# A change to a kernel

A Trainium2 kernel in raw Bass. Each change is traced through the code before it is run; then its result is given, and at the end why.

## The kernel

This version passes the check below. Parts that the changes do not touch are left out, as marked.

~~~python
from contextlib import ExitStack, contextmanager
import numpy as np
import concourse.bass as bass
from concourse import mybir
F32 = mybir.dt.float32
BF16 = mybir.dt.bfloat16
U32 = mybir.dt.uint32
F32R = mybir.dt.float32r
ALU = mybir.AluOpType
ACT = mybir.ActivationFunctionType
AX = mybir.AxisListType
P = 128
# ... lines 13 to 117 left out
def moe_stage(nc, g, name, w_up, w_down, gate_w, n_exp, gated, shared, loaded, prefetch=None):
# ... lines 119 to 149 left out
    with st.block() as block:
# ... lines 151 to 229 left out
        def _(v):
# ... lines 231 to 248 left out
            def choose(c):
# ... lines 250 to 252 left out
                for row, top, one in ((logit, top1, one1), (t2, top2, one2)):
# ... lines 254 to 261 left out
                    if one is one1:
                        link.then(v.scalar_tensor_tensor(t2[:], one1[:], -3.0e38, logit[:], ALU.mult, ALU.add))
                link.then(v.tensor_tensor(diff[:], top1[:], top2[:], ALU.subtract))
            def weigh(c):
# ... lines 266 to 270 left out
                assert link.at == GATE_OPS, link.at
# ... lines 272 to 485 left out
def linear_stage(nc, g, name, w, tables, q_scale, floor, loaded):
    st = Stage(nc, name)
    f = Front(st, g)
    rope = tables is not None
# ... lines 490 to 504 left out
    with st.block() as block:
        @block.vector
        def _(v):
# ... lines 508 to 512 left out
            def body(b, last):
# ... lines 514 to 557 left out
                assert m.at == PER, m.at
# ... lines 559 to 645 left out
class Fp4:
# ... lines 647 to 674 left out
    def round(self, v, r, rows=P, nb=None):
# ... lines 676 to 683 left out
        assert m.at == self.VEC_OPS
# ... lines 685 to 900 left out
class Steps:
# ... lines 902 to 907 left out
    def done(self, name, ins):
        assert self.names[self.k] == name, (self.names[self.k], name)
# ... lines 910 to 1033 left out
                                   start=(t == 0), stop=(t == CT - 1), skip_group_check=True)
                mm.then_inc(s_vup, 1)
                if not last:
                    f.turn(pe, c + 1, 1 - u, xn2)
            over_chunks(pe, body)
        @block.scalar
        def _(a):
            a.sem_inc(f.s_copied, 1)
            for s in s_first:
                a.sem_inc(s, 1)
            gain, bias = affine or (1.0, 0.0)
            for sem, n in loaded:
                a.wait_ge(sem, n)
            f.copy(a, 0, 0, gain, bias)
            def body(c, u, last):
                a.wait_ge(s_stored[u], (c - u) * 16 + 32)
                for side, b in enumerate(("bq", "bk")):
                    a.wait_ge(s_up[side], c + 1)
                    a.wait_ge(s_rest[side], c + 1)
                    a.activation(full[:, side, :], bank[side][:], ACT.Identity, bias=w[b])
                    a.activation(parts[:, u, side, 0, :], bank[side][:], ACT.Identity, bias=w[b]).then_inc(s_first[side], 1)
                if not last:
                    a.wait_ge(s_vup, c + 1)
                    f.copy(a, c + 1, 1 - u, gain, bias)
                for side in range(2):
                    a.wait_ge(s_rest[side], c + 2)
                    a.activation(parts[:, u, side, 1, :], rest[:, u, side, :], ACT.Copy).then_inc(s_second[side], 1)
            over_chunks(a, body)
PAIRS = [(0, 0), (0, 1), (1, 0), (1, 1), (0, 2), (2, 0)]
QK_ROWS = HD * len(PAIRS)
GH = 4
GROUPS = HEADS // GH
TPB = SEQ // P
def core_stage(nc, g, name, causal, q_parts, k_parts, m_dram, k_sb, values, att):
    st = Stage(nc, name)
    ROWS = QK_ROWS + 3
    NG = BATCH * GROUPS
    q_sb = st.sb("q_sb", [P, GROUPS, GH, SEQ], BF16)
    pr = st.sb("pr", [P, 2, 2, 2, CW])
    vals = st.sb("vals", [P, 2, TPB, GH, 32])
    oT = st.sb("oT", [P, 2, CW])
    mx = st.sb("mx", [P, GH * TPB, 2])
    mrow = st.sb("mrow", [P, GH * TPB])
    left = st.sb("left", [GH * TPB, P])
    nm = st.sb("nm", [GH * TPB, 3, P], BF16)
    rec = st.sb("rec", [P, 2, CT, GH])
    one = [st.ps(f"one{i}") for i in range(3)]
    two = [st.ps(f"two{i}", (P, 2, CW)) for i in range(2)]
    ps_o = st.ps("ps_o")
    tiles = []
    for h in range(GH):
        for qt in range(TPB):
            keys = (qt + 1) * P if causal else SEQ
            for kc in range(-(-keys // CW)):
                width = min(CW, keys - kc * CW)
                tiles.append((h, qt, kc, width, width - P if causal and (kc + 1) * CW >= keys else None))
    steps = []
    for c in range(2):
        for j in range((c + 1) * CT if causal else TPB):
            steps.append((c, j, max(0, j * P - c * CW) if causal else 0, causal and j >= c * CT))
    N1, N2 = len(tiles), len(steps)
    assert N2 % 2 == 0
    ends = [max(k for k, s in enumerate(steps) if s[0] == c) for c in range(2)]
    HEAD = N1 // 2
    def banked(events, before):
        uses, out = [], []
        for what, k, ahead in events:
            bank = None
            if what in ("first", "maxima", "out"):
                bank = len(uses) % len(one)
                for used in uses[-len(one):][:1] if len(uses) >= len(one) else before:
                    out.append(("free_" + used[0], *used[1:], bank))
                uses.append((what, k, ahead))
            out.append((what, k, ahead, bank))
        return out
    def plan(firsts, second, more):
        fill = []
        for ahead, ks in firsts:
            fill += [("first", k, ahead) for k in ks]
            if ks[-1] == N1 - 1:
# ... lines 1114 to 1124 stand in the diff
        for k in range(2, N2 + 2):
            for hp in range(2):
                if k < N2 or more:
                    events.append((f"second{hp}", k % N2, k // N2))
                slot()
            if k <= N2 or more:
                events.append(("weigh", (k - 1) % N2, (k - 1) // N2))
            if k - 1 in ends:
                moved = ends.index(k - 1)
                events.append(("move", moved, 0))
                slot(), slot()
            else:
                slot()
                if moved is not None:
# ... lines 1139 to 1145 stand in the diff
        def group(b, hq, firsts, before, second=True, more=1):
            for what, k, ahead, bank in banked(plan(firsts, second, more), before):
                emit(what, k, *after(b, hq, ahead), bank)
        group(0, 0, [(0, whole), (1, head)], [], False, 0)
        steady = [("first", HEAD - 1, 1), ("out", 1, -1)]
        with eng.Fori(0, BATCH - 1) as b:
            for hq in range(GROUPS):
                group(b, hq, [(1, tail), (2, head)], steady)
        for hq in range(GROUPS):
            left = GROUPS - 1 - hq
            group(BATCH - 1, hq, [(1, tail), (2, head)][:min(left, 2)], steady if left else [("maxima", 0, 0), ("out", 1, -1)], True, min(left, 1))
    (s_first, s_read, s_row, s_neg, s_mst, s_mld, s_second, s_exp, s_weighed, s_moved, s_turned, s_normed, s_rec, s_vals,
     s_zero, s_ones, s_low) = (
        st.sem(n) for n in ("first", "first_read", "row", "neg", "m_stored", "m_loaded", "second", "exp", "weighed", "moved",
                            "turned", "normed", "recip", "vals", "zero", "ones", "low"))
    s_loaded = [st.sem(f"loaded{i}") for i in range(GROUPS)]
    LOADS = 16 * (2 * len(PAIRS) + 1)
    def after(b, hq, n):
        return b + (hq + n) // GROUPS, (hq + n) % GROUPS
    with st.block() as block:
        @block.sync
        def _(sp):
            sp.sem_inc(s_mst, 16)
            sp.wait_ge(s_ones, 1)
            sp.wait_ge(s_zero, 1)
            def load(b, hq):
                sp.wait_ge(s_second, (b * GROUPS + hq + 1) * 2 * N2)
                for side, (dst, src) in enumerate(((q_sb, q_parts), (k_sb, k_parts))):
                    for r, pair in enumerate(PAIRS):
                        rows = src[pair[side], hq * GH * HD:(hq + 1) * GH * HD, bass.ds(b * SEQ, SEQ)]
                        sp.dma_start(dst[r * HD:(r + 1) * HD, hq], rows.rearrange("(h d) t -> d h t", d=HD)).then_inc(s_loaded[hq], 16)
                sp.dma_start(q_sb[QK_ROWS:ROWS, hq], q_sb[ROWS:ROWS + 3, hq]).then_inc(s_loaded[hq], 16)
            def maxima(b, hq):
                n = b * GROUPS + hq
                sp.wait_ge(s_neg, (n + 1) * 3)
                sp.dma_start(m_dram[bass.ds(n, 1)].rearrange("o j (r q) -> r (o j) q", q=P), nm[:]).then_inc(s_mst, 16)
                sp.wait_ge(s_mst, (n + 2) * 16)
                sp.dma_start(q_sb[QK_ROWS:ROWS, hq].rearrange("j h t -> j (h t)"),
                             m_dram[bass.ds(n, 1)].rearrange("o j n -> (o j) n")).then_inc(s_mld, 16)
            load(0, 0)
            load(0, 1)
            load(0, 2)
            maxima(0, 0)
            with sp.Fori(0, BATCH - 1) as b:
                for hq in range(GROUPS):
                    load(*after(b, hq, 3))
                    maxima(*after(b, hq, 1))
            for hq in range(GROUPS):
                if hq < GROUPS - 3:
                    load(BATCH - 1, hq + 3)
                if hq < GROUPS - 1:
                    maxima(BATCH - 1, hq + 1)
        @block.gpsimd
        def _(p):
            p.memset(q_sb[:], 0.0).then_inc(s_zero, 1)
            p.memset(vals[:], 0.0).then_inc(s_zero, 1)
            p.wait_ge(s_zero, 2)
            def copy(b, hq):
                p.wait_ge(s_weighed, (b * GROUPS + hq + 1) * N2)
                p.tensor_copy(vals[:, hq % 2, :, :, 0:HD + 1],
                              values[:, bass.ds(b * TPB, TPB), hq * GH:(hq + 1) * GH, :]).then_inc(s_vals, 1)
            with p.Fori(0, BATCH) as b:
                for hq in range(GROUPS):
                    copy(b, hq)
        @block.tensor
        def _(pe):
            pe.sem_inc(s_second, 8 * N2)
            pe.sem_inc(s_weighed, 2 * N2)
            pe.sem_inc(s_turned, 2)
            def emit(what, k, b, hq, bank):
                n = b * GROUPS + hq
                if what == "free_first":
                    pe.wait_ge(s_read, n * (N1 + 2) + k + 3)
                elif what == "free_maxima":
                    pe.wait_ge(s_read, (n + 1) * (N1 + 2) + 2)
                elif what == "free_out":
                    pe.wait_ge(s_normed, 2 * n + k + 2)
                elif what == "first":
                    h, qt, kc, width, mask = tiles[k]
                    if k == 0:
                        pe.wait_ge(s_loaded[hq], (b + 1) * LOADS)
                    mm = pe.matmul(one[bank][:, 0:width], q_sb[:, hq, h, qt * P:(qt + 1) * P],
                                   k_sb[:, hq, h, kc * CW:kc * CW + width], start=True, stop=mask is None)
                    if mask is not None:
# ... lines 1230 to 1234 left out
                elif what in ("second0", "second1"):
# ... lines 1236 to 1239 left out
                    pe.wait_ge(s_exp, (n * N2 + k) * 2 + hp + 1)
# ... lines 1241 to 1247 left out
                elif what == "weigh":
                    c, j, off, _ = steps[k]
                    pe.wait_ge(s_exp, (n * N2 + k) * 2 + 4)
# ... lines 1251 to 1265 left out
        def _(a):
            a.sem_inc(s_exp, 2)
            a.sem_inc(s_moved, 1)
            def emit(what, k, b, hq, bank):
                n = b * GROUPS + hq
                if what in ("second0", "second1"):
                    off, hp = steps[k][2], int(what[-1])
                    a.wait_ge(s_second, 8 * N2 + (n * N2 + k) * 2 + hp + 1)
                    a.wait_ge(s_weighed, n * N2 + k - 1 + 2 * N2)
                    a.activation(pr[:, k % 2, hp, :, off:CW], two[hp][:, :, off:CW], ACT.Exp, scale=HD ** -0.5).then_inc(s_exp, 1)
                elif what == "move":
                    a.wait_ge(s_weighed, 2 * N2 + n * N2 + ends[k] + 1)
# ... lines 1278 to 1281 left out
        def _(v):
# ... lines 1283 to 1287 left out
            def emit(what, k, b, hq, bank):
                n = b * GROUPS + hq
                base = n * (N1 + 2)
# ... lines 1291 to 1294 left out
                elif what == "rows":
                    v.wait_ge(s_read, base + N1 + 2)
                    v.tensor_reduce(mrow[:], mx[:], AX.X, ALU.max).then_inc(s_row, 1)
                elif what == "maxima":
                    v.wait_ge(s_first, base + N1 + 2)
# ... lines 1300 to 1304 left out
                    v.wait_ge(s_read, base + N1 + 4)
# ... lines 1306 to 1574 left out
def build(nc, d, out, parts=None):
    g = Globals()
    with ExitStack() as stack:
# ... lines 1578 to 1619 left out
        assert at + P <= 12800
# ... lines 1621 to 1641 left out
        assert at1 + 6 * P + 2 <= 9224
# ... lines 1643 to 1681 left out
        todo = range(12) if parts is None else parts
# ... lines 1683 to 1781 left out
~~~

## The check

Each version is built for the chip and then run in the instruction-level simulator with its race detector on. The run must end, and the outputs must be finite and agree with the reference within bounds. A version can fail by a data race, a semaphore race, a deadlock, NaN or inf, wrong values, a read of memory that it has not written, or a refusal by the build. The simulator fills memory that was never written with NaN and refuses most reads of bytes that still belong to an earlier tile. The race detector takes semaphore waits and drains, with what follows from them, as order. Queue order serves between TensorE's matmuls and transposes, except in the row-tile case below; on another engine it does not order a compute instruction's write after an earlier compute instruction's read, whatever the distance. It also counts as data races, when nothing orders them, two engines on one PSUM bank and 32-partition quadrant, reads included; two matmuls from different row tiles of one tiling mode into one bank and quadrant; and two Pool instructions in which different Q7 cores both read or both write the same 16 partitions, the cores being counted from each operand's start partition. A wait on an engine's compute instruction covers its earlier compute instructions. Most reads of SBUF or PSUM bytes last written under another tensor's name are refused, padding included.

## Change 1, to the kernel above

~~~diff
--- before.py
+++ after.py
@@ -1114,11 +1114,11 @@
                 fill += [("rows", 0, ahead), None, None, ("maxima", 0, ahead)]
         if not second:
             return [e for e in fill if e] + [(f"second{hp}", k, more) for k in range(2) for hp in range(2)] + [("weigh", 0, more)]
-        total, slots, events = len(fill), 4 * N2, []
+        total, slots, events = len(fill), 0, []
         def slot():
             nonlocal slots
-            n = -(-len(fill) // slots)
-            slots -= 1
+            slots += 1
+            n = slots * total // (4 * N2) - (total - len(fill))
             events.extend(e for e in fill[:n] if e)
             del fill[:n]
         moved = None
@@ -1139,7 +1139,7 @@
                     events.append(("out", moved, 0))
                     moved = None
                 slot()
-        assert moved is None and not fill, total
+        assert moved is None and not fill
         return events
     def over_groups(eng, emit):
         whole, head, tail = range(N1), range(HEAD), range(HEAD, N1)
~~~

### Trace

1. The diff, hunk by hunk.
 - Hunk 1: `total, slots, events = len(fill), 0, []`. `slots` now counts up.
 - Hunk 1, `slot()`: the batch becomes `slots * total // (4 * N2) - (total - len(fill))`, where it was `ceil(len(fill) / slots)`. It moves the `first`, `rows` and `maxima` events among `second`, `weigh`, `move` and `out`. That order drives PE, ACT and DVE, and the rotation over the three `one` banks.
 - Hunk 2: the assert loses only its message. No buffer, shape or semaphore is added.

2. Does the fill drain? The loop `for k in range(2, N2 + 2)` makes N2 trips. Each calls `slot()` twice for `hp`, then either `slot(), slot()` or two single calls: 4 per trip, 4*N2 in all. At the last call `4*N2*total // (4*N2) = total`, so everything left comes out. `total - len(fill)` counts consumed entries, Nones included. With `fill` empty (last group) n = 0. `assert moved is None and not fill` holds, so the builder's check closes.

3. Sizes. `SEQ` and `CW` are not printed. With two 512-column chunks and P = 128, TPB = 8, CT = 4. Non-causal: N1 = 64, N2 = 16, 64 slots. Causal: N1 = 48, N2 = 12, 48 slots. These are illustrative; step 6 does not depend on them.

4. Steady plan, firsts `[(1, tail), (2, head)]`, non-causal: total = 32 + 4 + 32 = 68. `maxima` is entry 36, released at the first s with `s*68//64 >= 36`, s = 34, in trip k = 10. The next group's `("second0", 0, 1)` comes from `(f"second{hp}", k % N2, k // N2)` at k = N2 = 16, after 56 slots. So `maxima` of n+1 precedes `second` of n+1 by 22 slots. Causal: total 52, entry 28 leaves at slot 26, and `second` of n+1 follows slot 40. Order kept.

5. Do the banks still rotate safely? `banked` recomputes a `free_` event before each use, from the event three uses back, or from `before` for the first three. In steady plans `before` names the last head `first` and the previous `out`. The new last slot may put that `first` after `out`, but both are waited for by `n * (N1 + 2) + k + 3` on `s_read` and `2 * n + k + 2` on `s_normed`. Each engine receives the same list. No conflict is shown here.

6. Epilogue, left = 1 (`hq = GROUPS - 2`, b = BATCH-1). `[(1, tail), (2, head)][:min(left, 2)]` leaves only `(1, tail)`, while `more = min(left, 1) = 1`. Thus `fill` is the tail, `rows`, None, None, `maxima`, with `maxima` last. Its release needs `slots * total // (4*N2) == total`, true only at slots = 4*N2, the very last call, for any sizes. Non-causal: total 36; slot 63 gives 63*36//64 = 35, slot 64 gives 36. Yet `second0` and `second1` for the next group are appended at k = N2 and k = N2+1, before it. The old formula released one entry per slot here and had `maxima` out at slot 36, against `second` of n+1 after slot 56.

7. Does `second` of n+1 need that `maxima`? Its matmul consumes `q_sb` rows `QK_ROWS:ROWS`, which sync fills in `maxima(b, hq)` with the DMA that increments `s_mld`. That DMA follows `sp.wait_ge(s_mst, (n + 2) * 16)` and `sp.wait_ge(s_neg, (n + 1) * 3)`. `s_neg` comes from DVE's handling of the maxima, behind `v.wait_ge(s_first, base + N1 + 2)`, which counts all N1 firsts plus the two PE maxima operations. PE's wait inside `second` is among left-out lines; `s_mld` is declared and incremented once per group and no printed engine waits on it, so its consumer is the reader of those rows.

8. Following the cycle: PE's in-order stream reaches `second0` for group GROUPS-1 and waits for `s_mld`. Sync waits for `s_neg`, DVE for `s_first`, and the missing `s_first` increments belong to PE's `maxima`, later on the same stream. With tail entries also unissued at that point, `rows` cannot have run either. Nothing else increments these semaphores to the needed value. The cycle is certain on every schedule.

9. Remaining places. Group (0, 0) returns before `slot` is defined, unchanged. left = 0 has empty `fill` and `more` = 0, harmless. Sync's `load` waits on `s_second` name only older groups.

10. Weighing: steady loops should run, then the penultimate group of the last batch blocks, since even pacing drops `maxima` behind the `second` that depends on it. Without the unseen wait the same order would be an unordered read of the rows, but the printed `s_mld` protocol points to the wait. Forecast: a deadlock.

Verdict before the run: it deadlocks (chance of passing: 4 in 100).

### Result

The version deadlocked.

~~~text
DeadlockException: Deadlock detected!
simulate(): machine quiescent with 9 timeline(s) still parked — deadlock:
  Core 0: PE waits for SP, SP waits for DVE, DVE waits for PE.
  The program has branches, so an instruction said to be still to come may never run.
  Core 0: PE is stuck at I-5630 (EventSemaphore, just before kernel.py:1243): core0_m_loaded (Sem168) is 240 and must be >= 256. SP I-2277 (DMACopy, kernel.py:1183) would add 16, but comes 1 instruction after I-2275, where SP is stuck.
  Core 0: SP is stuck at I-2275 (DMACopy, kernel.py:1181): core0_neg (Sem166) is 45 and must be >= 48. DVE I-8468 (TensorScalarPtr, kernel.py:1302) would add 1, but comes 5 instructions after I-8459, where DVE is stuck; 2 more instructions would add to it.
  Core 0: DVE is stuck at I-8459 (TensorReduce, kernel.py:1294): core0_first (Sem163) is 797 and must be >= 798. PE I-5642 (Matmult, kernel.py:1230) would add 1, but comes 10 instructions after I-5630, where PE is stuck; 1 more instruction would add to it.
  Core 0: PL is stuck at I-8497 (EventSemaphore): barrier_Pool_Activation_PE_DVE_SP_gather (Sem96) is 0 and must be >= 4. SP I-8494 (Drain, just before kernel.py:42) would add 1, but comes 3 instructions after I-2275, where SP is stuck; 159 more instructions would add to it.
  Core 0: ACT is stuck at I-6909
~~~

## Trying a fix

Steps 6 to 8 found this. PE wants `m_loaded` 256, SP `neg` 48, DVE `first` 798: group 15's maxima are missing. A repair must size that short plan's fill like a steady one, N1 + 4 entries, which places `maxima` before the next `second0` and keeps even pacing.

~~~diff
--- before.py
+++ after.py
@@ -1115,4 +1115,5 @@
         if not second:
             return [e for e in fill if e] + [(f"second{hp}", k, more) for k in range(2) for hp in range(2)] + [("weigh", 0, more)]
+        fill += [None] * (N1 + 4 - len(fill))
         total, slots, events = len(fill), 0, []
         def slot():
~~~

With N1 = 48 and N2 = 12 the short fill grows from 28 to 52 entries, so `maxima` leaves at slot 26 and the next `second0` follows slot 40. Steady plans gain no entries; the last group's are all None, and both still drain at slot 48. The new risk is a bank or buffer order in the final groups that the deadlock hid, but the short plan now follows the steady order that already ran, so the risk is small. Chance of passing: 94 in 100.

The patched version passed the check.

The run confirms that the padding cures the fault; by the code, the steady plans keep their even pacing and the short plan takes the steady rate. It was not run on a chip. The "must" before the patch is too strong: any order that issues `maxima` before the next `second0` breaks this cycle. No semaphore or wait is added. It gives up spreading the tail-only fill over all 48 slots: its last slots release only None. The cause's "group 15's maxima are missing" is incomplete: the increment to 798 is owed first by the `first` with k = 47.

## Why change 1 failed

The rule comes from the code and the message: an engine's stream cannot pass a wait whose increment depends on its own later instruction. Before the change, `-(-len(fill) // slots)` released at least one entry per slot while any was left, so the 28 entries of the short plan were out before slot 40. By the code, a chip would hang on the same semaphores; not run.

The trace in hindsight. Step 6 decided it. Step 8 is partly false: "the missing `s_first` increments belong to PE's `maxima`". The first one missing is the first with k = 47, since 15*50 + 47 = 797, and DVE is stuck at that earlier count, not yet at step 7's `base + N1 + 2` = 800. Step 8's own remark about unissued tail entries was right: by slot 40 only 40*28//48 = 23 are out. Step 7 inferred from unprinted lines that PE waits on `s_mld` in `second`; the message confirms a wait on it, with 240 against 256. Its "two PE maxima operations" do not fit the message: after the missing matmul it counts only one more instruction that adds to `s_first`, so the `+ 2` likely takes one of its two from elsewhere or from one instruction that adds both. Step 3's illustrative causal sizes, N1 = 48 and N2 = 12, fit the message. The other counts in steps 4 and 6 recount correctly.

To carry over. When a change alters how filler work is paced among dependent steps, evaluate the short prologue and epilogue lists too, and check that each producer is issued before the same engine's wait that depends on it.
